# A change to a kernel

A Trainium2 kernel in raw Bass. Each change is traced through the code before it is run; then its result is given, and at the end why.

## The inputs

The reference program's inputs, by name, type and shape:

~~~text
x: float32 [8, 256, 512]
ctx_2048: float32 [8, 256, 512]
mask_BxSxS2_ff0: float32 [8, 256, 256]
g_xattn: float32 [1]
g_ffn: float32 [1]
L0_xattn_wq: float32 [512, 512]
L0_xattn_bq: float32 [512]
L0_xattn_wk: float32 [512, 512]
L0_xattn_bk: float32 [512]
L0_xattn_wv: float32 [512, 512]
L0_xattn_bv: float32 [512]
L0_xattn_wo: float32 [512, 512]
L0_xattn_bo: float32 [512]
L0_ffn_w_gate: float32 [1408, 512]
L0_ffn_w_up: float32 [1408, 512]
L0_ffn_w_down: float32 [512, 1408]
L0_ffn_up_reorder_index: int32 [512]
L0_ffn_down_reorder_index: int32 [1408]
~~~

## The kernel

This version passes the check below. Parts that the changes do not touch are left out, as marked.

~~~python
from contextlib import ExitStack
import concourse.bass as bass
from concourse import mybir
F32 = mybir.dt.float32
BF16 = mybir.dt.bfloat16
FP16 = mybir.dt.float16
ALU = mybir.AluOpType
ACT = mybir.ActivationFunctionType
AX = mybir.AxisListType
P = 128
ROUND = 1.5 * 2.0**23
TWO20 = 2.0**20
# ... lines 13 to 16 left out
LEAD = 12
def need(eng, sem, count):
    if isinstance(count, int) and count <= 0:
        return
    eng.wait_ge(sem, count)
def need_alone(eng, passed, *waits):
    counts = [n if isinstance(n, int) else eng.to_reg(n) for _, n in waits]
    eng.wait_ge(*passed)
    for (sem, _), n in zip(waits, counts):
        need(eng, sem, n)
def build(nc, x, ctx_in, mask, g_xattn, g_ffn, wq, bq, wk, bk, wv, bv, wo, bo,
          w_gate, w_up, w_down, up_index, down_index, out):
    NB, N, C = x.shape
    L = ctx_in.shape[1]
    I = w_gate.shape[0]
    H = 16
    Dh = C // H
    NT = N // P
    CC = C // P
    IC = I // P
    LC = L // P
    HG = H // 4
    ISD = float(Dh) ** -0.5
    assert (NT, CC, LC, Dh, HG, SLOTS) == (2, 4, 2, 32, 4, H) and N == L == 256 and IC * P == I
    CHUNKS = [(0, 512), (512, 512), (1024, I - 1024)]
    NCH = len(CHUNKS)
# ... lines 43 to 49 stand in the diff
            return stack.enter_context(nc.sbuf_tensor(name, shape, dt))
        def sem(name):
            return stack.enter_context(nc.semaphore(name))
        wqT = sb("wqT", [P, CC, C], BF16)
        woT = sb("woT", [P, CC, C], BF16)
# ... lines 55 to 64 left out
        wd_scale = sb("wd_scale", [P, C])
        bq_col = sb("bq_col", [P, CC])
        bk_col = sb("bk_col", [P, CC])
# ... lines 68 to 70 left out
        w8_s = sb("w8_s", [P, 2, CC])
# ... lines 72 to 82 left out
        x_in = sb("x_in", [P, NT, C])
        c_in = sb("c_in", [P, NT, C])
        mask_sb = sb("mask_sb", [P, 2, NT, L])
# ... lines 86 to 97 stand in the diff
        ve = sb("ve", [P, NT])
        rstd = sb("rstd", [P, NT])
        xs = sb("xs", [P, 6, NT])
        prob = sb("prob", [P, 2, NT, L])
# ... lines 102 to 108 left out
        x2 = sb("x2", [P, NT, C])
# ... lines 110 to 118 left out
        ts_ = sb("ts", [P, 5, NT])
        mag = sb("mag", [P, 2, 512])
        q8 = sb("q8", [P, NT * I], BF16)
        centred = q8[:, 0:2 * NT * C].bitcast(F32).rearrange("p (t c) -> p t c", t=NT)
        neg_mean = xs[:, 5, :]
# ... lines 124 to 130 stand in the diff
                for n in ("s0", "s1", "t0", "t1", "o", "a", "g", "u")]
        S_BANK, T_BANK, O_BANK, A_BANK, G_BANK, U_BANK = bank[0:2], bank[2:4], bank[4], bank[5], bank[6], bank[7]
        V_BANK = (A_BANK, O_BANK)
        def half(bk_):
            return bk_[:, :].bitcast(BF16)
        names = """x_loaded ctx_loaded mask_loaded small_loaded row_loaded wq_loaded wk_loaded wv_loaded wo_loaded wf_loaded_0 wf_loaded_1
        wf_loaded_2 wf_loaded_3 index_loaded
# ... lines 138 to 144 stand in the diff
        u_scaled gu_ready t_ready t_scaled tT_ps tT_out_dve tT_out_act d_ps y2_ready out_ready stored""".split()
        s = {n: sem(n) for n in names}
        block = stack.enter_context(nc.Block())
        def ctxT(c):
            return c_in[:, c % 2, (c // 2) * L:(c // 2 + 1) * L]
        def k_bank(W, hf):
            return A_BANK if hf == 0 else O_BANK if W else G_BANK
# ... lines 152 to 154 left out
        def pieces(name, act=None):
            return [e for e in range(len(PRO)) if PRO[e][0] == name and (act is None or by_act(e) == act)]
        PRO_ACT = sum(by_act(e) for e in range(len(PRO)))
        PRO_DVE = len(PRO) - PRO_ACT
# ... lines 159 to 167 stand in the diff
            return isinstance(b, int) and b == 0
        def unit_of(w):
            if w < IC:
                return wgT, wg_scale, w, C, w
# ... lines 172 to 185 left out
        def _(sp):
            def load8(name, w):
                sp.dma_start(raw8[name], w.rearrange("(c p) i -> p c i", p=P)).then_inc(s[f"w{name}_loaded"], 16)
            load8("q", wq)
            load8("k", wk)
            def step(b, par, A):
# ... lines 192 to 195 left out
                sp.dma_start(x_in[:, :, :], x[bass.ds(b, 1)].rearrange("o (t p) c -> p (o t) c", p=P)).then_inc(s["x_loaded"], 16)
                if not first_step(b):
                    need_alone(sp, (s["wq_loaded"], 16), (s["v_ps"], 2 * b))
                sp.dma_start(c_in[:, :, :], ctx_in[bass.ds(b, 1)].rearrange("o (t p) c -> p (o t) c", p=P)).then_inc(s["ctx_loaded"], 16)
                if first_step(b):
                    load8("v", wv)
                    load8("o", wo)
# ... lines 203 to 219 stand in the diff
                step(b, b % 2, True)
            sp.wait_ge(s["stored"], 16 * NB)
        @block.gpsimd
        def _(pool):
            for name in ("out_ready",):
# ... lines 225 to 235 left out
            def load_unit(w):
                if w < 2 * IC:
# ... lines 238 to 240 left out
                    pool.indirect_dma_start(unit_raw(w), None, src, bass.IndirectOffsetOnAxis(ap=index[:, c:c + 1], axis=0)).then_inc(s[f"wf_loaded_{w % 4}"], 16)
# ... lines 242 to 247 left out
            def step(b, par, A, OLD, D, W):
                B2 = b - 2
                for slot in range(SLOTS):
# ... lines 251 to 266 left out
                    if A and slot == 0:
                        need_alone(pool, (s["pow_const"], 1), (s["x_moments"], b + 1))
                        pool.tensor_scalar(ve[:, :], mv[:, :, 1], EPS_LN, None, ALU.add).then_inc(s["x_var"], 1)
                        pool.wait_ge(s["x_var"], 2 * b + 1)
                        pool.tensor_tensor(rstd[:, :], ve[:, :], neg_half[:, :], ALU.pow).then_inc(s["x_var"], 1)
                    if D and OLD and slot == 1:
                        for t in range(NT):
                            pool.wait_ge(s["y_scaled"], 2 * B2 + t + 1)
                            pool.tensor_tensor(x2[:, t, :], rows[:, t, :], x_plus[:, par, t, :], ALU.add).then_inc(s["x2_ready"], 1)
                    if D and slot == 2:
                        need_alone(pool, (s["pow_const"], 1), (s["x2_moments"], b - 1))
                        pool.tensor_scalar(ve2[:, :], mv2[:, :, 1], EPS_LN, None, ALU.add).then_inc(s["x2_var"], 1)
                        pool.wait_ge(s["x2_var"], 2 * B2 + 1)
                        pool.tensor_tensor(rstd2[:, :], ve2[:, :], neg_half[:, :], ALU.pow).then_inc(s["x2_var"], 1)
                    if A and slot == 4:
                        if first_step(b):
                            pool.wait_ge(s["bias_ready"], 2)
                        pool.wait_ge(s["x_loaded"], 16 * (b + 1))
# ... lines 285 to 288 left out
                    if D and 6 <= slot < 6 + NT * NCH:
# ... lines 290 to 292 left out
                        if OLD:
                            pool.tensor_tensor(up[:, c % 2, 0:w], up[:, c % 2, 0:w], wu_scale[:, off:off + w], ALU.mult).then_inc(s["u_scaled"], 1)
                            pool.wait_ge(s["u_scaled"], 6 * B2 + c + 1)
                        pool.wait_ge(s["g_ready"], 1 + 6 * B2 + c + 1)
                        pool.tensor_tensor(up[:, c % 2, 0:w], gate[:, c % 2, 0:w], up[:, c % 2, 0:w], ALU.mult).then_inc(s["gu_ready"], 1)
# ... lines 298 to 304 stand in the diff
                    pool.wait_ge(s["stored"], 16 * (b - 1))
            step(0, 0, True, False, False, True)
            step(1, 1, True, True, False, True)
            for b in range(2, NB):
# ... lines 309 to 312 left out
        def _(act):
# ... lines 314 to 316 left out
            act.dma_start(bq_col[:, :], bq.rearrange("(c p) -> p c", p=P), allow_slow_non_contiguous=True).then_inc(s["small_loaded"], 16)
            act.dma_start(bk_col[:, :], bk.rearrange("(c p) -> p c", p=P), allow_slow_non_contiguous=True).then_inc(s["small_loaded"], 16)
            for n, g in enumerate((g_xattn, g_ffn)):
                act.dma_start(gates[:, n:n + 1], g.rearrange("(a n) -> a n", a=1).to_broadcast([P, 1])).then_inc(s["small_loaded"], 16)
            act.dma_start(bo_row[:, :], bo.rearrange("(a n) -> a n", a=1).to_broadcast([P, C])).then_inc(s["row_loaded"], 16)
            act.dma_start(bv_row[:, :], bv.rearrange("(a n) -> a n", a=1).to_broadcast([P, C])).then_inc(s["row_loaded"], 16)
            def pro_evac(name):
                for e in pieces(name, True):
                    o = PRO[e][1]
                    act.wait_ge(s["pro_turned"], e + 1)
# ... lines 327 to 335 left out
            act.wait_ge(s["small_loaded"], 64)
            act.activation(tgate[:, :], gates[:, :], ACT.Tanh).then_inc(s["tanh_ready"], 1)
            def step(b, par, A, NEW, OLD, D, W):
                B2 = b - 2
                def at_most(v, cap):
                    return min(v, cap) if isinstance(v, int) else v
                def mag_t(t, chunks):
                    act.wait_ge(s["t_scaled"], 8 * B2 + 4 * t + 4)
                    for k in chunks:
# ... lines 345 to 347 left out
                        act.activation(mag[:, J % 2, 0:w], t_sb[:, t, off:off + w], ACT.Abs, scale=ts_[:, 4, t:t + 1])
                        act.activation(t_sb[:, t, off:off + w], t_sb[:, t, off:off + w], ACT.Copy,
                                       scale=ts_[:, 3, t:t + 1]).then_inc(s["mag_ready"], 1)
                def mag_x2(t):
                    act.wait_ge(s["x2_scaled"], 5 * B2 + 5)
# ... lines 353 to 365 stand in the diff
                                   ACT.Copy).then_inc(s["ctxT_ready"], 1)
                for slot in range(SLOTS):
                    if first_step(b) and slot == 2:
                        pro_evac("v")
                    if first_step(b) and slot == 3:
                        round8("o", 1)
                    if first_step(b) and slot == 6:
                        act.wait_ge(s["wo_bc"], 1)
                        act.activation(wo_scale[:, :], O_BANK[:, :], ACT.Copy, scale=tgate[:, 0:1]).then_inc(s["wo_scale_ready"], 1)
                    if D and slot == 0:
                        act.wait_ge(s["oqT_ps"], b - 1)
# ... lines 377 to 383 stand in the diff
                        act.activation(turned[:, 2 * N:4 * N], A_BANK[:, :], ACT.Identity, bias=-ROUND).then_inc(s["xT_out_act"], 1)
                    if D and slot in (12, 14):
                        t = (slot - 12) // 2
                        act.wait_ge(s["tT_ps"], 1 + 2 * B2 + t + 1)
                        if t == 0:
                            act.wait_ge(s["q_ps"], at_most(2 * (b + 1), 2 * NB))
# ... lines 390 to 404 left out
                    if NEW if slot >= LEAD else OLD:
                        h = slot - LEAD if slot >= LEAD else slot + 4
                        hb = par if slot >= LEAD else 1 - par
                        act.wait_ge(s["masked"], n + 1)
# ... lines 409 to 415 left out
                    if NEW if slot > LEAD else OLD:
                        act.wait_ge(s["turned_ps"], n)
                        if isinstance(b, int) and n == 1:
                            act.wait_ge(s["pro_turned"], 4)
# ... lines 420 to 422 left out
                    if OLD and slot % 4 == 1:
# ... lines 424 to 426 left out
                        act.activation(oT[:, g, :], O_BANK[:, 0:N], ACT.Copy).then_inc(s["oT_ready"], 1)
                    if A and slot in (0, 1):
                        ctxT_out(slot)
                    if OLD and slot == 15:
                        act.wait_ge(s["o_scaled"], 4 * b)
                        for t in range(NT):
                            ins = act.activation(rows[:, t, :], rows[:, t, :], ACT.Identity, bias=ROUND,
# ... lines 434 to 440 stand in the diff
                            act.wait_ge(s["tT_ps"], 1 + 2 * B2)
                        for t in range(NT):
                            ins = act.activation(centred[:, t, :], x_in[:, t, :], ACT.Identity, bias=neg_mean[:, t:t + 1])
# ... lines 444 to 451 left out
                        mag_x2(0)
                        mag_x2(1)
# ... lines 454 to 464 stand in the diff
                        act.wait_ge(s["g_ready"], 1 + 6 * B2 + c + 1)
                        act.wait_ge(s["t_ready"], 1 + 6 * B2 + c)
                        act.activation(th[:, 0:w], gate[:, c % 2, 0:w], ACT.Tanh, scale=0.5).then_inc(s["tanh_done"], 1)
                    for u in W and wf_steps(b, slot) or []:
# ... lines 469 to 494 left out
        def _(pe):
# ... lines 496 to 498 left out
            def pro_turn(name):
                for e in pieces(name):
# ... lines 501 to 508 left out
                    else:
                        pe.wait_ge(s["w8_ints"], 1 if name == "q" else 2)
                        for o in range(2):
                            for c in range(CC):
                                ins = pe.transpose(half(pro_bank(e))[:, (o * CC + c) * P:(o * CC + c + 1) * P],
                                                   ints8[:, (2 * piece + o) * C + c * P:(2 * piece + o) * C + (c + 1) * P], ident_h[:, :])
                    ins.then_inc(s["pro_turned"], 1)
            pro_turn("k")
# ... lines 517 to 531 stand in the diff
                    else:
                        pe.wait_ge(s["q_scaled"], 2 * b + 1)
# ... lines 534 to 537 left out
                    ins.then_inc(s["q_ps"], 1)
                for slot in range(SLOTS):
                    n = 16 * b + slot - LEAD
                    hp = slot % 2
                    if first_step(b) and slot == 1:
                        pro_turn("v")
                    if first_step(b) and slot == 4:
# ... lines 545 to 551 stand in the diff
                        ins.then_inc(s["wo_bc"], 1)
                    if first_step(b) and slot == 6:
# ... lines 554 to 561 stand in the diff
                        for lc in range(LC):
                            for t in range(NT):
                                ins = pe.transpose(T_BANK[1 - hp][:, lc * N + t * P:lc * N + (t + 1) * P],
# ... lines 565 to 575 left out
                    if A and slot in (0, 1):
                        if slot == 0:
                            pe.wait_ge(s["ctx_loaded"], 16 * (b + 1))
                            need(pe, s["o_normed"], 2 * (b - 1))
                        else:
                            pe.wait_ge(s["ctxT_ready"], 2 * b + 1)
# ... lines 582 to 585 left out
                        ins.then_inc(s["ctxT_ps"], 1)
                    if OLD and slot % 4 == 1:
                        g = slot // 4
                        pe.wait_ge(s["turned_out"], 16 * (b - 1) + 4 * g + 4)
                        if g == 0:
# ... lines 591 to 597 stand in the diff
                            pe.wait_ge(s["sx_ready"], b + 1)
                        for lc in range(LC):
                            for j in range(4):
                                ins = pe.matmul(O_BANK[32 * j:32 * j + 32, 0:N],
# ... lines 602 to 612 left out
                    if OLD and slot == 14:
                        pe.wait_ge(s["oT_ready"], 4 * b)
                        if A:
                            pe.wait_ge(s["v_ready"], 2 * b + 2)
# ... lines 617 to 626 left out
                    if A and slot == 6:
# ... lines 628 to 630 left out
                        for t in range(NT):
                            ins = pe.matmul(O_BANK[:, N + t * P:N + (t + 1) * P], ones[:, :], diag[:, t, :], start=True, stop=True,
                                            skip_group_check=True)
# ... lines 634 to 647 left out
                    if A and slot in (2, 3):
                        hf = slot - 2
                        if hf == 0:
                            pe.wait_ge(s["ctxT_ready"], 2 * b + 2)
# ... lines 652 to 659 left out
                        ins.then_inc(s["k_ps"], 1)
                    if A and slot in (10, 11):
                        lt = slot - 10
                        if lt == 0:
                            pe.wait_ge(s["q_scaled"], 2 * b + 2)
# ... lines 665 to 669 left out
                        ins.then_inc(s["v_ps"], 1)
                    if A and slot in (4, 5):
# ... lines 672 to 678 stand in the diff
                            for t in range(NT):
                                ins = pe.transpose(A_BANK[:, c * N + t * P:c * N + (t + 1) * P],
                                                   centred[:, t, (2 * hf + c) * P:(2 * hf + c + 1) * P], ident[:, :])
                        ins.then_inc(s["xT_ps"], 1)
# ... lines 683 to 691 stand in the diff
                        for t, bk_ in enumerate((U_BANK, G_BANK)):
                            for c in range(CC):
# ... lines 694 to 696 left out
                    if D and 5 <= slot < 5 + NT * NCH:
                        c6 = slot - 5
                        t, (off, w) = c6 // NCH, CHUNKS[c6 % NCH]
# ... lines 700 to 706 stand in the diff
                                ins = pe.matmul(bk_[:, 0:w], x2T[:, c, t * P:(t + 1) * P], wT[:, c, off:off + w], start=(c == 0),
                                                stop=(c == CC - 1))
                            ins.then_inc(s[done], 1)
                    if A and slot == 7:
# ... lines 711 to 739 left out
        def _(dve):
# ... lines 741 to 754 left out
                dve.tensor_scalar(ints8, raw8[name].rearrange("p c i -> p (c i)"), ROUND, None, ALU.subtract).then_inc(s["w8_ints"], 1)
# ... lines 756 to 771 left out
            dve.wait_ge(s["small_loaded"], 64)
            dve.tensor_scalar(bq_col[:, :], bq_col[:, :], ISD, None, ALU.mult).then_inc(s["bias_ready"], 1)
            dve.wait_ge(s["row_loaded"], 32)
            dve.wait_ge(s["tanh_ready"], 1)
            dve.tensor_scalar(bo_row[:, :], bo_row[:, :], tgate[:, 0:1], None, ALU.mult).then_inc(s["bias_ready"], 1)
            pro_evac("q")
            def to_fp8(*jobs):
                for J, m, v, dst, w in jobs:
                    dve.wait_ge(s["mag_ready"], J + 1)
                    dve.scalar_tensor_tensor(v, m[:, 0:w], M_LEAST, v, ALU.max, ALU.add).then_inc(s["sum_ready"], 1)
                for J, m, v, dst, w in jobs:
# ... lines 783 to 787 left out
                    dve.scalar_tensor_tensor(dst, m[:, 0:w], M_LEAST, v, ALU.max, ALU.subtract).then_inc(s["q8_ready"], 1)
            def step(b, par, A, NEW, OLD, D, W):
                B2 = b - 2
                def at_most(v, cap):
                    return min(v, cap) if isinstance(v, int) else v
                def q_scale(hf):
                    dve.wait_ge(s["q_ps"], 2 * b + hf + 1)
                    if hf == 0:
# ... lines 796 to 817 stand in the diff
                        need(dve, s["pv_done"], 4 * (b - 1))
                    dve.tensor_tensor(v_sb[:, par, lt, :], V_BANK[lt][:, :], bv_row[:, :], ALU.add).then_inc(s["v_ready"], 1)
                def t_chunk(c):
# ... lines 821 to 825 left out
                    dve.scalar_tensor_tensor(t_sb[:, t, off:off + w], th[:, 0:w], 1.0, up[:, c % 2, 0:w], ALU.add,
                                             ALU.mult).then_inc(s["t_ready"], 1)
                def t_to_fp8(t, chunks):
                    if t == 0 and 0 in chunks:
                        dve.wait_ge(s["xT_ps"], at_most(2 * (b + 1), 2 * NB))
                        dve.wait_ge(s["tT_ps"], 1 + 2 * B2)
# ... lines 832 to 844 stand in the diff
                    if first_step(b) and slot == 2:
                        pro_evac("v")
# ... lines 847 to 854 left out
                    if A and slot == 0:
                        dve.wait_ge(s["x_loaded"], 16 * (b + 1))
# ... lines 857 to 864 left out
                        dve.tensor_scalar(neg_mean[:, :], mv[:, :, 0], -1.0, None, ALU.mult).then_inc(s["x_neg_mean"], 1)
                    if D and slot == 0:
                        dve.wait_ge(s["oqT_ps"], b - 1)
                        dve.wait_ge(s["d_ps"], 1 + 2 * B2)
                        dve.tensor_scalar(turned[:, 0:2 * N], G_BANK[:, :], ROUND, None, ALU.subtract).then_inc(s["oq_out_dve"], 1)
                    n = 16 * b + slot - LEAD
                    hp = slot % 2
                    if NEW if slot >= LEAD else OLD:
                        hb = par if slot >= LEAD else 1 - par
                        masks = [(s["mask_loaded"], 16 * (b + 1))] if slot == LEAD else []
                        need_alone(dve, (s["consts"], 3), (s["scored"], n + 1), (s["turned_ps"], n - 1), *masks)
                        for t in range(NT):
                            ins = dve.tensor_tensor_reduce(prob[:, hp, t, :], S_BANK[hp][:, t * L:(t + 1) * L], mask_sb[:, hb, t, :],
                                                           -1.0, 3.4e38, ALU.add, ALU.min, neg_max[:, hp, t:t + 1])
                        ins.then_inc(s["masked"], 1)
                    if A and slot == 5:
                        dve.wait_ge(s["xT_ps"], 2 * b + 1)
                        need(dve, s["y_ps"], 2 * (b - 1))
                        dve.tensor_scalar(turned[:, 0:2 * N], A_BANK[:, :], ROUND, None, ALU.subtract).then_inc(s["xT_out_dve"], 1)
# ... lines 884 to 887 left out
                    if A and slot == 7:
                        dve.wait_ge(s["sx_ps"], b + 1)
                        dve.tensor_copy(sx_row[:, :], O_BANK[:, N:2 * N]).then_inc(s["sx_ready"], 1)
                    if D and slot in (12, 14):
                        t = (slot - 12) // 2
                        dve.wait_ge(s["tT_ps"], 1 + 2 * B2 + t + 1)
                        if t == 0:
                            dve.wait_ge(s["q_ps"], at_most(2 * (b + 1), 2 * NB))
                        else:
                            dve.wait_ge(s["d_ps"], 1 + 2 * B2 + 1)
                        dve.tensor_copy(turned[:, 0:8 * P], half(G_BANK)).then_inc(s["tT_out_dve"], 1)
                    if A and slot in (11, 12):
                        v_out(slot - 11)
                    if OLD and slot in (14, 15):
                        t = slot - 14
                        if t == 0:
                            dve.wait_ge(s["exped"], 16 * b)
                            dve.reciprocal(rinv[:, :], row_sum[:, 1 - par, :]).then_inc(s["sums_inv"], 1)
# ... lines 906 to 917 left out
                    if D and 6 <= slot < 6 + NT * NCH:
# ... lines 919 to 922 left out
                        dve.scalar_tensor_tensor(gate[:, c % 2, 0:w], G_BANK[:, 0:w], x2s[:, 5, t:t + 1], wg_scale[:, off:off + w],
                                                 ALU.mult, ALU.mult).then_inc(s["g_ready"], 1)
                        if not OLD:
                            dve.wait_ge(s["u_ps"], 1 + 6 * B2 + c + 1)
                            dve.scalar_tensor_tensor(up[:, c % 2, 0:w], U_BANK[:, 0:w], x2s[:, 5, t:t + 1], wu_scale[:, off:off + w],
                                                     ALU.mult, ALU.mult).then_inc(s["u_ready"], 1)
                    for u in W and wf_steps(b, slot) or []:
                        if u < W_UNITS:
# ... lines 931 to 936 left out
                            dve.tensor_scalar(wf_s[:, p4:p4 + 1], wf_max[:, p4:p4 + 1], 1.0 / 448.0, None, ALU.mult).then_inc(s["wf_scaled"], 1)
                            dve.wait_ge(s["wf_scaled"], k0 + 2)
                            dve.reciprocal(wf_r[:, p4:p4 + 1], wf_s[:, p4:p4 + 1]).then_inc(s["wf_scaled"], 1)
                            dve.tensor_scalar(diag_w[:, p4, :], ident[:, :], wf_s[:, p4:p4 + 1], None, ALU.mult).then_inc(s["wf_diag"], 1)
                            dve.wait_ge(s["wf_scaled"], k0 + 3)
                            dve.tensor_scalar(wf_r20[:, p4:p4 + 1], wf_r[:, p4:p4 + 1], TWO20, None, ALU.mult).then_inc(s["wf_scaled"], 1)
# ... lines 943 to 947 left out
                        if u >= 2:
                            v = u - 2
                            dstT, _, i, width, _ = unit_of(v)
                            dve.wait_ge(s["wf_turned"], v + 1)
                            nt_ = min(8, width // P)
# ... lines 953 to 959 stand in the diff
                    if D and slot == 1:
                        for t, bk_ in enumerate((U_BANK, G_BANK)):
                            dve.wait_ge(s["y_ps"], 2 * B2 + t + 1)
                            dve.scalar_tensor_tensor(rows[:, t, :], bk_[:, :], os_[:, 1, t:t + 1], wo_scale[:, :], ALU.mult,
                                                     ALU.mult).then_inc(s["y_scaled"], 1)
                        if not OLD:
                            dve.wait_ge(s["stored"], 16 * B2)
                            for t in range(NT):
                                dve.wait_ge(s["y_scaled"], 2 * B2 + t + 1)
                                dve.tensor_tensor(x2[:, t, :], rows[:, t, :], x_plus[:, par, t, :], ALU.add).then_inc(s["x2_ready"], 1)
                    if A and slot == 2:
# ... lines 971 to 974 left out
                        dve.tensor_tensor(xs[:, 1, :], xs[:, 0, :], rstd[:, :], ALU.mult).then_inc(s["x_scaled"], 1)
                        dve.wait_ge(s["x_scaled"], 5 * b + 2)
                        dve.tensor_scalar(xs[:, 2, :], xs[:, 1, :], 1.0 / 127.0, EPS_Q, ALU.mult, ALU.max).then_inc(s["x_scaled"], 1)
                        dve.wait_ge(s["x_scaled"], 5 * b + 3)
                        dve.reciprocal(xs[:, 3, :], xs[:, 2, :])
                        dve.tensor_scalar(xs[:, 1, :], xs[:, 2, :], ISD, None, ALU.mult).then_inc(s["x_scaled"], 1)
                        dve.wait_ge(s["x_scaled"], 5 * b + 4)
                        dve.tensor_tensor(xs[:, 4, :], xs[:, 3, :], rstd[:, :], ALU.mult).then_inc(s["x_scaled"], 1)
# ... lines 983 to 991 left out
                    if D and slot == 3:
# ... lines 993 to 999 left out
                        dve.tensor_scalar(x2s[:, 1, :], x2s[:, 0, :], 1.0 / 448.0, None, ALU.mult).then_inc(s["x2_scaled"], 1)
                        dve.tensor_scalar(x2s[:, 2, :], x2s[:, 0, :], 1.0 / 448.0 / TWO20, None, ALU.mult).then_inc(s["x2_scaled"], 1)
                        dve.wait_ge(s["x2_scaled"], 5 * B2 + 3)
# ... lines 1003 to 1010 stand in the diff
                            ins = dve.tensor_scalar(diag[:, t, :], ident[:, :], xs[:, 1, t:t + 1], None, ALU.mult)
# ... lines 1012 to 1019 stand in the diff
                        t_to_fp8(0, (0, 1) if slot == 10 else (2,))
                    if D and slot in (12, 13):
                        t_to_fp8(1, (0, 1) if slot == 12 else (2,))
                    if D and slot == 5 + NT * NCH:
# ... lines 1024 to 1031 stand in the diff
                        k0 = 8 * B2 + 4 * t
                        dve.tensor_reduce(ts_[:, 0, t:t + 1], t_sb[:, t, :], AX.X, ALU.max, apply_absolute_value=True).then_inc(s["t_scaled"], 1)
                        dve.wait_ge(s["t_scaled"], k0 + 1)
                        dve.tensor_scalar(ts_[:, 1, t:t + 1], ts_[:, 0, t:t + 1], 1.0 / 448.0, None, ALU.mult).then_inc(s["t_scaled"], 1)
                        dve.tensor_scalar(ts_[:, 2, t:t + 1], ts_[:, 0, t:t + 1], 1.0 / 448.0 / TWO20, None, ALU.mult).then_inc(s["t_scaled"], 1)
                        dve.wait_ge(s["t_scaled"], k0 + 3)
                        dve.reciprocal(ts_[:, 3:5, t:t + 1], ts_[:, 1:3, t:t + 1]).then_inc(s["t_scaled"], 1)
# ... lines 1039 to 1053 stand in the diff
                step(b, b % 2, True, True, True, True, False)
            step(NB, 0, False, False, True, True, False)
            step(NB + 1, 1, False, False, False, True, False)
# ... lines 1057 to 1078 left out
~~~

## The check

Each version is built for the chip and then run in the instruction-level simulator with its race detector on. The run must end, and the outputs must be finite and agree with the reference within bounds. A version can fail by a data race, a semaphore race, a deadlock, NaN or inf, wrong values, a read of memory that it has not written, or a refusal by the build. The simulator fills memory that was never written with NaN and refuses most reads of bytes that still belong to an earlier tile.

## Change 1, to the kernel above

~~~diff
--- before.py
+++ after.py
@@ -43,7 +43,6 @@
     W_UNITS = 2 * IC + CC
     JOBS_W = 2 * IC + CC * NCH
     JOBS = NT + NT * NCH
-    REP = 16 * 16
     assert JOBS_W % 2 == 0 and JOBS % 2 == 0
     with ExitStack() as stack:
         def sb(name, shape, dt=F32):
@@ -86,12 +85,11 @@
         x_plus = sb("x_plus", [P, 2, NT, C])
         xq = sb("xq", [P, NT, C], BF16)
         turned = sb("turned", [P, IC * P], BF16)
-        hi = sb("hi", [P, CC, N], FP16)
-        lo = sb("lo", [P, CC, N], FP16)
-        qf = sb("qf", [P, 2, N])
+        y2 = sb("y2", [P, C])
+        raw_o = sb("raw_o", [P, CC, C])
         sx_row = sb("sx_row", [P, N])
-        kk = sb("kk", [P, 2, H, L], FP16)
-        qq = sb("qq", [P, 2, H, N], FP16)
+        kf = sb("kf", [P, 2, CC, L])
+        qf = sb("qf", [P, 2, CC, N])
         v_sb = sb("v_sb", [P, 2, LC, C])
         stats = sb("stats", [P, NT, 6])
         mv = sb("mv", [P, NT, 2])
@@ -124,7 +122,6 @@
         ve2, rstd2 = var2[:, 0, :], var2[:, 1, :]
         xT = turned[:, 0:CC * N].rearrange("p (c n) -> p c n", c=CC)
         tT = turned[:, :].rearrange("p (c n) -> p c n", c=IC)
-        y2 = qf[:, :, :].rearrange("p a b -> p (a b)")
         diag_w = th[:, 0:4 * P].rearrange("p (a b) -> p a b", a=4)
         up_h = up[:, :, :].rearrange("p a b -> p (a b)").bitcast(BF16)
         bank = [stack.enter_context(nc.psum_tensor(f"bank_{n}", [P, 512], F32))
@@ -138,7 +135,7 @@
         consts_zero consts pow_const bias_ready tanh_ready w8_scaled w8_rounded w8_ints pro_turned pro_out_act pro_out_dve
         wo_diag wo_bc wo_scale_ready wf_scaled wf_diag wf_turned wf_out_dve wf_out_act
         x_stats x_moments x_neg_mean x_var x_centred x_plus_ready x_scaled x_rounded xT_ps xT_out_dve xT_out_act x_diag sx_ps
-        sx_ready ctxT_ps ctxT_ready k_ps k_hi k_lo q_ps q_scaled q_hi q_lo k_stacked q_stacked v_ps v_ready
+        sx_ready ctxT_ps ctxT_ready k_ps k_ready q_ps q_scaled q_ready v_ps v_ready
         scored masked exped turned_ps turned_out pv_done oT_ready sums_inv
         o_ps o_normed o_scaled o_rounded oqT_ps oq_out_dve oq_out_act y_ps y_scaled x2_ready x2_stats x2_moments x2_var
         x2_centred x2_scaled mag_ready mag_floored pool_sum_ready sum_ready q8_ready x2T_ps x2T_ready g_ps u_ps g_ready u_ready tanh_done
@@ -159,9 +156,9 @@
         def pro_bank(e):
             return (S_BANK + T_BANK)[e % 4]
         raw8 = {"k": probT[:, :, :, :].rearrange("p a b c -> p (a b c)"),
-                "v": qq[:, 1, :, :].rearrange("p h n -> p (h n)").bitcast(F32),
-                "q": kk[:, 1, :, :].rearrange("p h n -> p (h n)").bitcast(F32),
-                "o": qq[:, 0, :, :].rearrange("p h n -> p (h n)").bitcast(F32)}
+                "v": qf[:, :, :, :].rearrange("p a c n -> p (a c n)"),
+                "q": kf[:, :, :, :].rearrange("p a c n -> p (a c n)"),
+                "o": raw_o[:, :, :].rearrange("p c i -> p (c i)")}
         raw8 = {name: r.rearrange("p (c i) -> p c i", c=CC) for name, r in raw8.items()}
         ints8 = rows[:, :, :].rearrange("p t c -> p (t c)").bitcast(BF16)
         def first_step(b):
@@ -203,17 +200,6 @@
                     sp.wait_ge(s["wq_loaded"], 16)
                 need_alone(sp, (s["wq_loaded"], 16), (s["masked"], 16 * (b - 1)))
                 sp.dma_start(mask_sb[:, par, :, :], mask[bass.ds(b, 1)].rearrange("o (t p) l -> p (o t) l", p=P)).then_inc(s["mask_loaded"], 16)
-                for name, stack_, rows_of in (("k", kk, ((0, 2), (1, 3))), ("q", qq, ((0, 1), (2, 3)))):
-                    for part, part_rows, ready in ((hi, rows_of[0], s[name + "_hi"]), (lo, rows_of[1], s[name + "_lo"])):
-                        free = [(s["scored"], 16 * (b - 1))] if name == "k" and part is hi else []
-                        need_alone(sp, (s["wq_loaded"], 16), *free, (ready, 2 * b + 2))
-                        if first_step(b) and name == "q" and part is hi:
-                            sp.wait_ge(s["w8_ints"], 2)
-                            sp.wait_ge(s["pro_turned"], pieces("v")[-1] + 1)
-                        for r in part_rows:
-                            for j in range(4):
-                                sp.dma_start(stack_[32 * r:32 * r + 32, par, j:H:4, :],
-                                             part[32 * j:32 * j + 32, :, :]).then_inc(s[name + "_stacked"], 16)
             step(0, 0, True)
             step(1, 1, True)
             for b in range(2, NB):
@@ -298,7 +284,7 @@
                     if D and OLD and slot in (13, 15):
                         t = (slot - 13) // 2
                         pool.wait_ge(s["y2_ready"], 1 + 2 * B2 + t + 1)
-                        pool.tensor_tensor(x2[:, t, :], x2[:, t, :], y2, ALU.add).then_inc(s["out_ready"], 1)
+                        pool.tensor_tensor(x2[:, t, :], x2[:, t, :], y2[:, :], ALU.add).then_inc(s["out_ready"], 1)
                 if D:
                     pool.wait_ge(s["out_ready"], 1 + 2 * (b - 1))
                     pool.dma_start(out[bass.ds(b - 2, 1)].rearrange("o (t p) c -> p (o t) c", p=P), x2[:, :, :]).then_inc(s["stored"], 16)
@@ -353,13 +339,13 @@
                     act.wait_ge(s["q8_ready"], JOBS_W + JOBS * B2 + t - 1)
                     act.activation(mag[:, t, :], rows[:, t, :], ACT.Abs, scale=x2s[:, 4, t:t + 1])
                     act.activation(rows[:, t, :], rows[:, t, :], ACT.Copy, scale=x2s[:, 3, t:t + 1]).then_inc(s["mag_ready"], 1)
-                def k_high(hf):
+                def k_out(hf):
                     act.wait_ge(s["k_ps"], 2 * b + hf + 1)
-                    need(act, s["q_stacked"], REP * b)
+                    need(act, s["scored"], 16 * (b - 1))
                     for o in range(2):
-                        ins = act.activation(hi[:, 2 * hf + o, :], k_bank(W, hf)[:, o * L:(o + 1) * L], ACT.Identity,
+                        ins = act.activation(kf[:, par, 2 * hf + o, :], k_bank(W, hf)[:, o * L:(o + 1) * L], ACT.Identity,
                                              bias=bk_col[:, 2 * hf + o:2 * hf + o + 1])
-                    ins.then_inc(s["k_hi"], 1)
+                    ins.then_inc(s["k_ready"], 1)
                 def ctxT_out(hf):
                     act.wait_ge(s["ctxT_ps"], 2 * b + hf + 1)
                     act.activation(c_in[:, :, hf * L:(hf + 1) * L], A_BANK[:, :].rearrange("p (c l) -> p c l", c=2),
@@ -377,7 +363,7 @@
                         act.wait_ge(s["d_ps"], 1 + 2 * B2)
                         act.activation(turned[:, 2 * N:4 * N], U_BANK[:, :], ACT.Identity, bias=-ROUND).then_inc(s["oq_out_act"], 1)
                     if A and slot == 4:
-                        k_high(1)
+                        k_out(1)
                     if A and slot == 6:
                         act.wait_ge(s["xT_ps"], 2 * b + 2)
                         need(act, s["y_ps"], 2 * (b - 1))
@@ -434,7 +420,7 @@
                                                  scale=os_[:, 2, t:t + 1])
                         ins.then_inc(s["o_rounded"], 1)
                     if A and slot == 3:
-                        k_high(0)
+                        k_out(0)
                     if A and slot == 0:
                         act.wait_ge(s["x_neg_mean"], b + 1)
                         if not (isinstance(b, int) and b < 2):
@@ -454,11 +440,10 @@
                     if A and slot in (7, 8):
                         hf = slot - 7
                         act.wait_ge(s["q_scaled"], 2 * b + hf + 1)
-                        act.wait_ge(s["k_stacked"], REP * (b + 1))
                         for o in range(2):
-                            ins = act.activation(hi[:, 2 * hf + o, :], qf[:, o, :], ACT.Identity,
+                            ins = act.activation(qf[:, par, 2 * hf + o, :], qf[:, par, 2 * hf + o, :], ACT.Identity,
                                                  bias=bq_col[:, 2 * hf + o:2 * hf + o + 1])
-                        ins.then_inc(s["q_hi"], 1)
+                        ins.then_inc(s["q_ready"], 1)
                     if D and 6 <= slot < 6 + NT * NCH:
                         c = slot - 6
                         w = CHUNKS[c % NCH][1]
@@ -517,15 +502,18 @@
             pro_turn("q")
             def step(b, par, A, NEW, OLD, D, W):
                 B2 = b - 2
-                def score(slot):
+                def score_pair(slot):
                     n = 16 * b + slot - LEAD
                     h = (slot + 4) % SLOTS
                     hb = 1 - par if slot < LEAD else par
-                    need(pe, s["masked"], n - 1)
+                    need(pe, s["masked"], n)
                     for t in range(NT):
-                        ins = pe.matmul(S_BANK[slot % 2][:, t * L:(t + 1) * L], qq[:, hb, h, t * P:(t + 1) * P], kk[:, hb, h, :],
-                                        start=(t == 0), stop=True, skip_group_check=True)
-                    ins.then_inc(s["scored"], 1)
+                        for i in range(2):
+                            c, r = (h + i) // 4, 32 * ((h + i) % 4)
+                            ins = pe.matmul(S_BANK[(slot + i) % 2][:, t * L:(t + 1) * L], qf[r:r + 32, hb, c, t * P:(t + 1) * P],
+                                            kf[r:r + 32, hb, c, :], start=(t == 0), stop=True, skip_group_check=True)
+                            if t == NT - 1:
+                                ins.then_inc(s["scored"], 1)
                 def project_q(hf):
                     if hf == 0:
                         pe.wait_ge(s["xT_out_act"], b + 1)
@@ -545,7 +533,7 @@
                         pro_turn("o")
                     if first_step(b) and slot == 5:
                         pe.wait_ge(s["wo_diag"], 1)
-                        pe.wait_ge(s["k_lo"], 2)
+                        pe.wait_ge(s["k_ready"], 2)
                         for c in range(CC):
                             ins = pe.matmul(O_BANK[:, c * P:(c + 1) * P], ones[:, :], y2[:, c * P:(c + 1) * P], start=True, stop=True,
                                             skip_group_check=True)
@@ -554,8 +542,8 @@
                         pe.wait_ge(s["pro_out_act"], PRO_ACT)
                         pe.wait_ge(s["pro_out_dve"], PRO_DVE)
                         pe.wait_ge(s["wo_scale_ready"], 1)
-                    if NEW if slot >= LEAD else OLD and slot < LEAD - 1:
-                        score(slot + 1)
+                    if slot % 2 == 1 and (NEW if slot >= LEAD else OLD and slot < LEAD - 1):
+                        score_pair(slot + 1)
                     if NEW if slot > LEAD else OLD:
                         pe.wait_ge(s["exped"], n)
                         need(pe, s["turned_out"], n - 2)
@@ -591,7 +579,7 @@
                             pe.wait_ge(s["v_ready"], 2 * b)
                         need(pe, s["oT_ready"], 4 * (b - 1) + g)
                         if A and W and g == 1:
-                            pe.wait_ge(s["k_lo"], 2 * b + 2)
+                            pe.wait_ge(s["k_ready"], 2 * b + 2)
                         if A and g == 3:
                             pe.wait_ge(s["v_ready"], 2 * b + 2)
                         if A and g == 2:
@@ -672,7 +660,7 @@
                         hf = slot - 4
                         if hf == 0:
                             pe.wait_ge(s["x_rounded"], b + 1)
-                            pe.wait_ge(s["k_lo"], 2 * b + 1)
+                            pe.wait_ge(s["k_ready"], 2 * b + 1)
                         else:
                             pe.wait_ge(s["xT_out_dve"], b + 1)
                         for c in range(2):
@@ -683,9 +671,8 @@
                     if A and slot == 6:
                         project_q(0)
                     if NEW and slot == LEAD - 1:
-                        pe.wait_ge(s["k_stacked"], REP * (b + 1))
-                        pe.wait_ge(s["q_stacked"], REP * (b + 1))
-                        score(slot + 1)
+                        pe.wait_ge(s["q_ready"], 2 * b + 2)
+                        score_pair(slot + 1)
                     if D and slot == 0:
                         pe.wait_ge(s["oq_out_dve"], b - 1)
                         pe.wait_ge(s["oq_out_act"], b - 1)
@@ -700,7 +687,7 @@
                         if c6 == 0:
                             pe.wait_ge(s["x2T_ready"], b - 1)
                             if A:
-                                pe.wait_ge(s["k_lo"], 2 * b + 2)
+                                pe.wait_ge(s["k_ready"], 2 * b + 2)
                         for bk_, wT, free, done in ((G_BANK, wgT, "g_ready", "g_ps"), (U_BANK, wuT, "u_ready", "u_ps")):
                             pe.wait_ge(s[free], 1 + 6 * B2 + c6)
                             for c in range(CC):
@@ -796,22 +783,12 @@
                         dve.wait_ge(s["sx_ready"], b + 1)
                         if first_step(b):
                             dve.wait_ge(s["wo_bc"], 1)
-                        if not (isinstance(b, int) and b < 2):
-                            dve.wait_ge(s["out_ready"], 1 + 2 * B2)
-                    else:
-                        dve.wait_ge(s["q_lo"], 2 * b + 1)
+                        need(dve, s["scored"], 16 * (b - 1))
                     for o in range(2):
                         c = 2 * hf + o
-                        ins = dve.scalar_tensor_tensor(qf[:, o, :], A_BANK[:, o * N:(o + 1) * N], w8_s[:, 0, c:c + 1], sx_row[:, :],
+                        ins = dve.scalar_tensor_tensor(qf[:, par, c, :], A_BANK[:, o * N:(o + 1) * N], w8_s[:, 0, c:c + 1], sx_row[:, :],
                                                        ALU.mult, ALU.mult)
                     ins.then_inc(s["q_scaled"], 1)
-                def q_low(hf):
-                    dve.wait_ge(s["q_hi"], 2 * b + hf + 1)
-                    for o in range(2):
-                        c = 2 * hf + o
-                        ins = dve.scalar_tensor_tensor(lo[:, c, :], qf[:, o, :], bq_col[:, c:c + 1], hi[:, c, :], ALU.add,
-                                                       ALU.subtract)
-                    ins.then_inc(s["q_lo"], 1)
                 def v_out(lt):
                     dve.wait_ge(s["v_ps"], 2 * b + lt + 1)
                     if lt == 0:
@@ -832,13 +809,6 @@
                     to_fp8(*[(JOBS_W + JOBS * B2 + NT + NCH * t + k, mag[:, (NT + NCH * t + k) % 2, :],
                               t_sb[:, t, off:off + w], q8[:, t * I + off:t * I + off + w], w)
                              for k, (off, w) in enumerate(CHUNKS) if k in chunks])
-                def k_low(hf):
-                    dve.wait_ge(s["k_hi"], 2 * b + hf + 1)
-                    for o in range(2):
-                        c = 2 * hf + o
-                        ins = dve.scalar_tensor_tensor(lo[:, c, :], k_bank(W, hf)[:, o * L:(o + 1) * L], bk_col[:, c:c + 1], hi[:, c, :],
-                                                       ALU.add, ALU.subtract)
-                    ins.then_inc(s["k_lo"], 1)
                 def x2_to_fp8(t):
                     to_fp8((JOBS_W + JOBS * B2 + t, mag[:, t, :], rows[:, t, :], xq[:, t, :], C))
                 for slot in range(SLOTS):
@@ -953,7 +923,6 @@
                             dve.tensor_copy(dstT[:, 0:nt_, i * P:(i + 1) * P],
                                             half(G_BANK)[:, 0:nt_ * P].rearrange("p (c o) -> p c o", o=P)).then_inc(s["wf_out_dve"], 1)
                     if A and slot == 8:
-                        q_low(0)
                         q_scale(1)
                     if D and 7 <= slot < 6 + NT * NCH:
                         t_chunk(slot - 7)
@@ -1003,8 +972,6 @@
                         dve.reciprocal(x2s[:, 3:5, :], x2s[:, 1:3, :]).then_inc(s["x2_scaled"], 1)
                         dve.wait_ge(s["x2_var"], 2 * (b - 1))
                         dve.tensor_tensor(x2s[:, 5, :], x2s[:, 1, :], rstd2[:, :], ALU.mult).then_inc(s["x2_scaled"], 1)
-                    if A and slot == 3:
-                        k_low(0)
                     if A and slot == 4:
                         need(dve, s["sx_ps"], b)
                         for t in range(NT):
@@ -1012,8 +979,6 @@
                         ins.then_inc(s["x_diag"], 1)
                     if D and slot == 4:
                         x2_to_fp8(0)
-                    if A and slot == 4:
-                        k_low(1)
                     if D and slot == 4:
                         x2_to_fp8(1)
                     if D and slot in (10, 11):
@@ -1024,8 +989,6 @@
                         t_chunk(NT * NCH - 1)
                     if A and slot == 7:
                         q_scale(0)
-                    if A and slot == 9:
-                        q_low(1)
                     if D and slot in (9, 11):
                         t = (slot - 9) // 2
                         dve.wait_ge(s["t_ready"], 1 + 6 * B2 + NCH * (t + 1))
@@ -1039,15 +1002,12 @@
                     if D and slot in (13, 15):
                         t = (slot - 13) // 2
                         dve.wait_ge(s["d_ps"], 1 + 2 * B2 + t + 1)
-                        if t == 0:
-                            dve.wait_ge(s["q_hi"], at_most(2 * (b + 1), 2 * NB))
-                        else:
-                            dve.wait_ge(s["out_ready"], 1 + 2 * B2 + 1)
-                        dve.scalar_tensor_tensor(y2, G_BANK[:, :], ts_[:, 1, t:t + 1], wd_scale[:, :], ALU.mult,
+                        dve.wait_ge(s["out_ready"], 1 + 2 * B2 + t)
+                        dve.scalar_tensor_tensor(y2[:, :], G_BANK[:, :], ts_[:, 1, t:t + 1], wd_scale[:, :], ALU.mult,
                                                  ALU.mult).then_inc(s["y2_ready"], 1)
                         if not OLD:
                             dve.wait_ge(s["y2_ready"], 1 + 2 * B2 + t + 1)
-                            dve.tensor_tensor(x2[:, t, :], x2[:, t, :], y2, ALU.add).then_inc(s["out_ready"], 1)
+                            dve.tensor_tensor(x2[:, t, :], x2[:, t, :], y2[:, :], ALU.add).then_inc(s["out_ready"], 1)
             step(0, 0, True, True, False, False, True)
             step(1, 1, True, True, True, False, True)
             for b in range(2, NB):
~~~

### Trace

1. Hunks in order.
   - `REP` goes.
   - `hi`, `lo`, `kk`, `qq` and the small `qf` go. New are `y2` [P,C], `raw_o`, and fp32 `kf` and `qf` [P,2,4,256].
   - The `y2` alias goes. Semaphores `k_hi`, `k_lo`, `q_hi`, `q_lo`, `k_stacked`, `q_stacked` become `k_ready` and `q_ready`.
   - `raw8` "v" and "q" now lie over all of `qf` and `kf`; "o" is `raw_o`.
   - The SP stacking DMAs go. Pool's add reads `y2[:, :]`.
   - ACT: `k_out` writes `kf`, and slots 7 and 8 add the bias in place in `qf`.
   - PE: `score_pair` issues two heads with K=32 into both S banks. `k_lo` waits become `k_ready`, and the slot 11 waits become `q_ready`.
   - DVE: `q_scale` writes `qf[:, par, c]` after a `scored` wait. `q_low` and `k_low` go, and the `y2` waits change.

2. Shapes. `raw8` needs CC*C = 2048 fp32 per partition. `qf` and `kf` hold 2*4*256 = 2048 each, and `raw_o` 4*512 = 2048. Removed bytes are 4096+2048+32768 = 38912, added are 2048+3*8192 = 26624, so SBUF use shrinks.

3. Does the head layout agree? The old DMA took `part[32*j:32*j+32, :, :]` into heads `j:H:4`, so head h lies in chunk h//4, partitions 32*(h%4). `score_pair` uses `c, r = (h + i) // 4, 32 * ((h + i) % 4)`. Trips: slot 12 gives h=0, heads 0 and 1 at r=0 and 32; slot 14 gives h=2, r=64 and 96; slot 16 gives (16+4)%16=4, chunk 1, `hb = par`. Next step slot 2 gives h=6 and `1 - par`; slot 10 gives h=14, chunk 3. All 16 heads are covered once. The old product (hi+lo)(hi+lo) equals the fp32 one up to rounding, so the values hold.

4. Are the row-tiled matmuls legal and free of bank clashes? The Trainium skill's TensorE page allows start partitions 0/32/64/96 for row tiles, and its PSUM page forbids two different row tiles in one bank at once. i=0 goes to bank (slot)%2 = 0, i=1 to bank 1; at t=1 each row tile returns to its own bank. The next pair (r=64, 96) waits `need(pe, s["masked"], n)`, so all earlier heads were computed and read. Each bank's t=0 has start, clearing the bits; t=1 lands on columns 256 to 511 with clear bits and overwrites. Fp32 operands on PE already occur (`ones`, `diag`). Closed.

5. Counts of `scored`: at t=1, i=0 increments, then i=1, both on PE, which completes matmuls in order. DVE's wait `n + 1` for head n is met by that head's own final matmul. While DVE reads bank 0, PE can only be writing bank 1.

6. Does the tighter `masked` wait close a cycle? PE at odd slot s, head m, waits for m+1, hence DVE's mask in slot s. That mask wants `scored` m+1 (issued at slot s-2 or 11) and `turned_ps` m-1 (PE slot s-1). DVE's earlier work must also not need PE from slot s on.
   - s=3: DVE slot 1 needs `y_ps`, issued by PE in the `y` work with slot 0.
   - s=7: DVE slots 5 and 6 need `xT_ps` 2b+1 (PE slot 4) and the first `g_ps` (slot 5).
   - s=9: DVE slot 7 needs `sx_ps` and `q_ps` 2b+1, both PE slot 6. Slot 8 needs `q_ps` 2b+2; the trigger for `project_q(1)` is in lines left out, though `if A and slot == 7` stands there.
   - s=13: DVE slots 11 and 12 need `v_ps` from PE slots 10 and 11, and `tT_ps`.
   - s=15: DVE slot 14 needs `tT_ps` again. The PE lines for `tT` are left out; the consumers at 12 and 14 show no need of slot 15.
   - Slot 11: n = 16b, head 16b-1 is masked in DVE slot 11, whose predecessors need PE slots up to 9 for `g_ps`.
   No cycle in the printed lines.

7. Buffer reuse. `kf[:, par]` of batch b overwrites batch b-2. `k_out` waits `scored` 16*(b-1), precisely all heads through b-2; for b=2 that is 16. `q_scale(0)` waits the same, and `q_scale(1)` follows on DVE. Those scores were issued by step b-1 slot 9, so no deadlock. With b=0 or 1, `need` skips and the prologue's contents matter instead.

8. Prologue aliasing on `kf`. Raw q now lies under `kf[:, 0]`, which ACT writes in step 0 slot 3. DVE reads raw q into `ints8` and increments `w8_ints`; PE's `pro_turn("q")` waits 1, then comes the k projection, whose `k_ps` ACT waits for. A chain orders the last read before the write.

9. Aliasing on `qf`. Raw v now lies under `qf[:, 0]` too, and DVE writes that in step 0 slot 7 without the old SP wait on `pro_turned`. The question is whether every reader of raw v is finished. PE runs `pro_turn("v")` at slot 1 and `project_q(0)` at slot 6; `q_ps` >= 1 follows the v transposes in PE order, and any ACT or DVE rounding precedes those transposes. Closed by `dve.wait_ge(s["q_ps"], 2 * b + hf + 1)`. `raw_o` has no other user.

10. New reads of `kf` and `qf` by PE. Slot 11 waits `q_ready` 2b+2. For k: step 0 waits `k_ready` 2 in slot 5, step 1 waits 2b+2 at g==1, later steps wait 2b+2 at c6==0. ACT's in-place bias waits `q_scaled` 2b+hf+1; `bq_col` was scaled by DVE before its first `q_scaled`. `bk_col` is behind `small_loaded` 64.

11. PSUM after `k_low` goes. ACT is the only reader of the k banks. A_BANK is retaken at slot 4 after `k_ready` 2b+1; O_BANK (W steps) or G_BANK after 2b+2. `q_scale(1)` still waits its own `q_ps`, and PE refills A_BANK only after `q_scaled` 2b+1.

12. `y2`. First use is the `wo` broadcast, read by PE before `wo_bc`, on which DVE waits in step 0 slot 7. Later t=0 waits `out_ready` 1+2*B2 and t=1 waits 2+2*B2, so Pool or DVE has read the prior contents. At B2=0 the initial Pool increment meets the 1. The old waits on `q_hi` served only the alias with `qf`.

13. SP loses its waits at `q_lo`, so the next `x_in` load can be issued sooner. Its own guard stands in lines 192 to 195, left out. Printed guards hold without the removed block: `c_in` behind `v_ps` 2b, the mask behind `masked` 16*(b-1).

14. Weighing: no printed line yields a fault. The riskiest new access is `q_scale(0)` over raw v in `qf`, closed by the `q_ps` wait in PE order. The remaining risk is the unseen `x_in` guard and the tighter `masked` wait. The forecast is a pass.

Verdict before the run: it passes the check (chance of passing: 82 in 100).

### Result

The version failed with a semaphore race.

~~~text
SemaphoreRace: DVE (I-6535) waits for semaphore $102 mask_loaded >= 16, which can be met by SP (I-60) (incremented it to 16) and also by SP (I-69) (incremented it to 32): on hardware the wait may pass after either.
~~~

## Trying a fix

The message says that DVE's wait for `mask_loaded` >= 16, in step 0 slot 12, can be met by SP's I-60 (to 16) or by I-69 (to 32). These are the mask loads of steps 0 and 1. In step 1 `masked` has count 0 and is skipped, and `v_ps` 2 comes from PE slot 11, which needs no mask. So I-69 is ordered neither after DVE's wait nor after I-60's increments. Later steps have the same gap: `masked` 16*(b-1) is reached in slot 11 of step b-1, before DVE's slot 12 wait for 16*b. Deleting SP's stacking block, with its DMAs and waits, set this off. A repair can order each mask load after the previous increment. A wait in the existing guard covers every step without restoring the stacking.

~~~diff
--- before.py
+++ after.py
@@ -199,5 +199,5 @@
                     load8("o", wo)
                     sp.wait_ge(s["wq_loaded"], 16)
-                need_alone(sp, (s["wq_loaded"], 16), (s["masked"], 16 * (b - 1)))
+                need_alone(sp, (s["wq_loaded"], 16), (s["masked"], 16 * (b - 1)), (s["mask_loaded"], 16 * b))
                 sp.dma_start(mask_sb[:, par, :, :], mask[bass.ds(b, 1)].rearrange("o (t p) l -> p (o t) l", p=P)).then_inc(s["mask_loaded"], 16)
             step(0, 0, True)
~~~

SP now sees `mask_loaded` reach 16*b before it issues load b, so the next increment follows all those that DVE's wait counts. At b=0 the count is skipped. The wait needs only a load that SP issued one step earlier, so it closes no cycle. `ctx_loaded` stays ordered through PE and `v_ps`. The remaining risk is the `x_in` guard, which is not printed, or another order that the stacking block supplied. A pass is likely. Chance of passing: 85 in 100.

The patched version passed the check.

The pass bears out that ordering each mask load after the previous load's increments is enough; the patched version was not run on a chip. The added count cures the race and keeps the whole change. It gives up having two mask loads in flight. Raising the guard to `masked` 16*(b-1)+1 would instead order the load after DVE's wait, but no run tested it. The `x_in` guard, not printed, raised no fault in the run.

## Why change 1 failed

Where loads share a semaphore, an increment that a wait does not count is safe only when it is ordered after that wait or after the increments that the wait counts. Before the change, the second order likely came from the stacking DMAs queued behind mask 0: ACT waited for `k_stacked`, and `q_hi` and `q_lo` carried that to SP before its next mask load. The queue part of this is inferred.

A chip could be harmed by the failing version (not run): the Trainium skill's page on DMA says that two DMAs in flight on one semaphore can fill the count before the first has landed, so DVE could read stale `mask_sb`.

The trace in hindsight. Step 13 went wrong. It noticed that SP loses its waits, then closed with "Printed guards hold without the removed block", naming "the mask behind `masked` 16*(b-1)". That guard protects the buffer, where parity already separates b=0 from b=1. It was never put in numbers for b=1, and `mask_loaded` was never treated as a counter that successive loads share.

The printed lines were enough to raise the fault, though the guard of `x_in` in lines 192 to 195 is not printed. The SP load increments `mask_loaded` for every b and DVE waits for `16 * (b + 1)`, so each load needed an order against the wait before it or against the increments which that wait counts. The load for b=3 shows the same hole in the printed guards: it needs `masked` 32, which can be reached before DVE's wait for 48 at head 32. Whether the `x_in` guard orders that load cannot be read from the printed lines, and the message reports only the first two loads. The patched version orders this load in any case, since its count grows with b.

Step 14 repeated the error with "no printed line yields a fault". It placed the remaining risk in the `x_in` guard and in the `masked` wait, and the run failed on neither.

To carry over. When a change removes DMAs or waits from a queue, recheck every semaphore that later loads on that queue share: for each wait, the next load's increment must be ordered after it or after the increments that it counts, with the guard worked out in numbers for the first steps, where it may be zero.
